# A change to a kernel

A Trainium2 kernel in raw Bass. Each change is traced through the code before it is run; then its result is given, and at the end why.

## The inputs

From the reference program:

~~~python
kernel_name = 'mk_decoder_postln_d2_seqx_r8_3e023a'
~~~

The reference program's inputs, by name, type and shape:

~~~text
x: float32 [4, 512, 128]
ctx_1024: float32 [4, 77, 128]
L0_attn_ln_gamma: float32 [128]
L0_attn_ln_beta: float32 [128]
L0_attn_Wq: float32 [128, 1024]
L0_attn_Wk: float32 [128, 1024]
L0_attn_Wv: float32 [128, 1024]
L0_attn_Wo: float32 [1024, 128]
L0_xattn_Wq: float32 [128, 1024]
L0_xattn_bq: float32 [1024]
L0_xattn_Wk: float32 [128, 1024]
L0_xattn_bk: float32 [1024]
L0_xattn_Wv: float32 [128, 1024]
L0_xattn_bv: float32 [1024]
L0_xattn_Wo: float32 [1024, 128]
L0_xattn_bo: float32 [128]
L0_xattn_ln_gamma: float32 [128]
L0_xattn_ln_beta: float32 [128]
L0_ffn_router_w: float32 [8, 128]
L0_ffn_w1: float32 [8, 512, 128]
L0_ffn_b1: float32 [8, 512]
L0_ffn_w2: float32 [8, 128, 512]
L0_ffn_b2: float32 [8, 128]
L1_attn_Wq: float32 [128, 1024]
L1_attn_Wk: float32 [128, 1024]
L1_attn_Wv: float32 [128, 1024]
L1_attn_Wg: float32 [128, 1024]
L1_attn_Wa: float32 [128, 16]
L1_attn_ba: float32 [16]
L1_attn_Wo: float32 [1024, 128]
L1_attn_gn_w: float32 [1024]
L1_attn_gn_b: float32 [1024]
L1_xattn_Wq: float32 [128, 512]
L1_xattn_Wk: float32 [128, 512]
L1_xattn_Wv: float32 [128, 512]
L1_xattn_Wo: float32 [512, 128]
L1_xattn_bo: float32 [128]
L1_ffn_Wr: float32 [128, 8]
L1_ffn_br: float32 [8]
L1_ffn_W1: float32 [8, 128, 256]
L1_ffn_b1: float32 [8, 256]
L1_ffn_W2: float32 [8, 256, 128]
L1_ffn_b2: float32 [8, 128]
~~~

## The kernel

This version passes the check below. Parts that the changes do not touch are left out, as marked.

~~~python
from contextlib import ExitStack
import concourse.bass as bass
from concourse import mybir
P = 128
ALU = mybir.AluOpType
ACT = mybir.ActivationFunctionType
AX = mybir.AxisListType.X
F32 = mybir.dt.float32
BF16 = mybir.dt.bfloat16
U32 = mybir.dt.uint32
F32R = mybir.dt.float32r
NB = 4
S = 512
NT = S // P
D = 128
DH = 64
C = 77
H = 16
NPAIR = H // 2
HX1 = 8
E = 8
FT0 = 4
FT1 = 2
EPS = 1e-5
UNITS = H * NT
PB, PC, PD, PE_, PF = 4, 8, 12, 16, 20
WORKS = 24
WORK = 27296
PW = H * C + P - C + 1
COLS = {}
# ... lines 31 to 35 left out
NCOLS = _n
ROWS = {"xg": (0, 128), "xb": (128, 256), "ba": (256, 272), "br": (272, 280)}
NROWS = 280
CONSTS = {"ident": (0, 128), "upto": (128, 256), "after": (256, 384), "block": (384, 512), "iota": (512, 520),
          "sel": (520, 536), "mask": (536, 1048), "heads": (1048, 1050)}
NCONSTS = 1050
def decoder(nc, T):
    with ExitStack() as ctx:
        def sb(name, shape, dt=F32):
            return ctx.enter_context(nc.sbuf_tensor(name, shape, dt))
        sems = {}
        def sem(name):
            if name not in sems:
                sems[name] = ctx.enter_context(nc.semaphore(name))
            return sems[name]
        bank = [ctx.enter_context(nc.psum_tensor(f"bank{i}", [P, S], F32)) for i in range(8)]
        x_all = sb("x_all", [P, NB * NT, D])
        xT_all = sb("xT_all", [P, NB, S])
        yT = sb("yT", [P, S])
        res = sb("res", [P, NT, D])
        OT = sb("OT", [P, NPAIR, S])
        W0 = sb("W0", [P, 8192])
# ... lines 58 to 72 left out
        with nc.sbuf_tensor("split", [P, 12 * S], F32R) as split:
            pass
        work = sb("work", [P, WORK])
        HALF = (slice(0, DH), slice(DH, P))
        def col(name, i=0):
            return cols[:, COLS[name][0] + i:COLS[name][0] + i + 1]
        ident = cst[:, 0:128]
        upto = cst[:, 128:256]
        after = cst[:, 256:384]
        block = cst[:, 384:512]
        iota = cst[:, 512:520]
        def carve(at, n, count=1):
            return [work[:, at + i * n:at + (i + 1) * n] for i in range(count)], at + n * count
        (xn,), a = carve(12 * S, S)
        xnT = [W1[:, 4096 + i * S:4096 + (i + 1) * S] for i in range(2)]
        q1A, q2A, k1A = ([split[:, (4 * i + j) * S:(4 * i + j + 1) * S] for j in range(4)] for i in range(3))
# ... lines 89 to 130 left out
        spl_m = sb("spl_m", [16, S], BF16)
        def v3(ap, n):
            return ap.rearrange("p (n k) -> p n k", n=n)
        wqA, wkA, wvA, woA = (W0[:, i * 1024:(i + 1) * 1024] for i in range(4))
        wqB, wkB, wvB, woB = (W1[:, i * 1024:(i + 1) * 1024] for i in range(4))
        w1C, w2C = W0[:, 0:4096], W0[:, 4096:8192]
        wqD, wkD, wvD, wgD, woD = (W1[:, i * 1024:(i + 1) * 1024] for i in range(5))
        wqE, wkE, wvE, woE = (W0[:, i * 512:(i + 1) * 512] for i in range(4))
        w1F, w2F = W1[:, 0:2048], W1[:, 2048:4096]
        ctxT = sb("ctxT", [P, NB * C])
        def out_w(ph):
            return {0: woA, 1: woB, 3: woD, 4: woE}[ph]
        def o_slot(w, p):
            if w // NB == 3:
                s = (8 * (w % NB) + p) % 12
                return OT[:, s, :] if s < 8 else oxD[s - 8]
            return OT[:, p, :]
        CROSS = {1: dict(n="B", w0=PB, np=NPAIR, wq=wqB, wk=wkB, wv=wvB, bias=True),
                 4: dict(n="E", w0=PE_, np=HX1 // 2, wq=wqE, wk=wkE, wv=wvE, bias=False)}
        MOE = {2: dict(n="C", w0=PC, ft=FT0, w1=w1C, w2=w2C, b1="b1_0", r=0, func=ACT.Gelu),
               5: dict(n="F", w0=PF, ft=FT1, w1=w1F, w2=w2F, b1="b1_1", r=1, func=ACT.Relu)}
        TAIL = {0: (10, 15, 16, 16, 22), 1: (1, 3, 4, 5, 8), 2: (3, 5, 6, 8, 11), 3: (4, 5, 6, 6, 7),
                4: (1, 3, 4, 5, 8), 5: (3, 5, 6, 8, 11)}
        def cross_tail(tail, w0, u):
            for b in range(NB - 1):
                k = u - 4 * b - 6
                if 0 <= k < 4:
                    for s in range(2 * k, 2 * k + 2):
                        tail(w0 + b, s)
        def tail_steps(w):
            if w // NB in (1, 4) and w % NB < NB - 1:
                return (0, 2, 4, 5, 6)
            return (0, 1, 2, 2, 3) if w == PD - 1 else TAIL[min((w + 1) // NB, 5)]
        def out_pieces(w):
            return 4 if w < NB - 1 else 1
        y_ready, yT_ready, yt_ready = sem("y_ready"), sem("yT_ready"), sem("yt_ready")
        x_ready, xTp_ready, xT_ready = sem("x_ready"), sem("xTp_ready"), sem("xT_ready")
        dve_chain, act_chain, pool_chain = sem("dve_chain"), sem("act_chain"), sem("pool_chain")
        dma_in = {k: sem("dma_" + k) for k in ("x", "small", "A", "B", "C", "D", "E", "F", "out")}
        consts_ready = sem("consts_ready")
        def loaded(eng, what, n=1):
            eng.wait_ge(dma_in[what], 16 * n)
        DMA_COUNT = {"x": 4, "small": 7, "A": 4, "B": 5, "C": 2, "D": 5, "E": 4, "F": 2}
        ENDS = {0: [("a_pv", 32), ("a_o", 32)],
# ... lines 175 to 178 left out
        def enter(eng, ph):
            for name, value in ENDS[ph - 1]:
                eng.wait_ge(sem(name), value)
        owner = {}
        where = {}
        def take(pe, i, reader, value):
            if i in owner:
                s, n = owner[i]
                pe.wait_ge(s, n)
            owner[i] = (reader, value)
            return bank[i]
        turn = [0]
        def take_next(pe, key, reader, value):
            i = 6 + turn[0] % 2
            turn[0] += 1
            where[key] = bank[i]
            return take(pe, i, reader, value)
        block_ctx = ctx.enter_context(nc.Block())
        @block_ctx.sync
        def _(sp):
            sp.dma_start(x_all[:, 0:4, :], T["x"][0].rearrange("(t p) d -> p t d", p=P)).then_inc(dma_in["x"], 16)
            sp.dma_start(cst[:, 0:520], T["consts"][:, 0:520]).then_inc(dma_in["small"], 16)
            sp.dma_start(work[:, 26000:26530], T["consts"][:, 520:1050]).then_inc(dma_in["small"], 16)
# ... lines 202 to 204 left out
            for b in range(1, NB):
                sp.dma_start(x_all[:, 4 * b:4 * b + 4, :], T["x"][b].rearrange("(t p) d -> p t d", p=P))\
                    .then_inc(dma_in["x"], 16)
            sp.dma_start(v3(woA, 8), T["L0_attn_Wo"].rearrange("(n p) d -> p n d", p=P)).then_inc(dma_in["A"], 16)
# ... lines 209 to 233 left out
            for b in range(NB):
                sp.wait_ge(x_ready, PF + b + 1)
                sp.dma_start(T["out"][b].rearrange("(t p) d -> p t d", p=P), x_all[:, 4 * b:4 * b + 4, :])\
                    .then_inc(dma_in["out"], 16)
            sp.wait_ge(dma_in["out"], 16 * NB)
        @block_ctx.tensor
        def _(pe):
            mm = nc.tensor.matmul
            def tail(w, s, last=False):
                ph = w // NB
                at = tail_steps(w)
                k, pieces = s - at[0], out_pieces(w)
                if 0 <= k < pieces and ph in (0, 1, 3, 4):
                    n = 4 if ph == 4 else 8
                    if k == 0:
                        pe.wait_ge(sem({0: "a_o", 1: "B_o", 3: "d_og", 4: "E_o"}[ph]), n * (w % NB + 1))
                        take_next(pe, ("y", w), yT_ready, w + 1)
                    for p in range(k * n // pieces, (k + 1) * n // pieces):
                        m = mm(where["y", w][:, :], out_w(ph)[:, p * P:(p + 1) * P], o_slot(w, p),
                               start=(p == 0), stop=(p == n - 1))
                    if k == pieces - 1:
                        m.then_inc(y_ready, 1)
                if s == at[1]:
                    pe.wait_ge(yT_ready, w + 1)
                    out = take_next(pe, ("yt", w), sem("sum_done"), w + 1)
                    for t in range(NT):
                        m = nc.tensor.transpose(out[:, t * P:(t + 1) * P], yT[:, t * P:(t + 1) * P], ident)
                    m.then_inc(yt_ready, 1)
                if s == at[4] and w < PF:
                    pe.wait_ge(x_ready, w + 1)
                    out = take_next(pe, ("xT", w), xT_ready, w + 1)
                    b = w % NB
                    for t in range(NT):
                        m = nc.tensor.transpose(out[:, t * P:(t + 1) * P], x_all[:, 4 * b + t, :], ident)
                    m.then_inc(xTp_ready, 1)
            def a_norm_T(b):
                pe.wait_ge(sem("a_xn"), b + 1)
                out = take_next(pe, ("a_xn", b), sem("a_xnT"), b + 1)
                for t in range(NT):
                    m = nc.tensor.transpose(out[:, t * P:(t + 1) * P], v3(xn, NT)[:, t, :], ident)
                m.then_inc(sem("a_xnp"), 1)
            def a_v(b, hf, t):
                n = 8 * b + 4 * hf + t
                pe.wait_ge(sem("a_xnT"), b + 1)
                out = take_next(pe, ("a_v", n), sem("a_vs"), n + 1)
                mm(out[:, :], xnT[b % 2][:, t * P:(t + 1) * P], wvA[:, hf * S:(hf + 1) * S], start=True, stop=True)\
                    .then_inc(sem("a_vp"), 1)
            def a_qk(g, w, ready, done):
                b, p = g // 8, g % 8
                pe.wait_ge(sem("a_xnT"), b + 1)
                out = take_next(pe, (ready, g), sem(done), g + 1)
                mm(out[:, :], w[:, p * P:(p + 1) * P], xnT[b % 2], start=True, stop=True).then_inc(sem(ready), 1)
            def a_scores(u):
                g, hh, t = u // 8, (u // 4) % 2, u % 4
                if u % 8 == 0:
                    pe.wait_ge(sem("a_qs"), g + 1)
                    pe.wait_ge(sem("a_qd"), g + 1)
                    pe.wait_ge(sem("a_ks"), g + 1)
                out = take(pe, u % 3, sem("a_e"), u + 1)
                i = 2 * (g % 2) + hh
                k = k1A[i]
                mm(out[:, :], q1A[i][:, t * P:(t + 1) * P], k, start=True, stop=False)
                mm(out[:, :], q2A[i][:, t * P:(t + 1) * P], k, start=False, stop=True).then_inc(sem("a_s"), 1)
            def a_turn(u):
                pe.wait_ge(sem("a_n"), u + 1)
                out = take(pe, 3 + u % 2, sem("a_pt"), u + 1)
                for k in range(NT):
                    m = nc.tensor.transpose(out[:, k * P:(k + 1) * P], pA[u % 5][:, k * P:(k + 1) * P], ident)
                m.then_inc(sem("a_t"), 1)
            def a_out(g, k):
                b, p = g // 8, g % 8
                if k == 0:
                    pe.wait_ge(sem("a_pt"), 8 * g + 8)
                    pe.wait_ge(sem("a_vs"), 8 * b + 4 * (p // 4) + 4)
                    take(pe, 5, sem("a_o"), g + 1)
                for hh in range(2):
                    m = mm(bank[5][hh * DH:(hh + 1) * DH, :], v3(vA[p // 4], NT)[:, k, (2 * (p % 4) + hh) * DH:(2 * (p % 4) + hh + 1) * DH],
                           v3(ptA[(2 * g + hh) % 4], NT)[:, k, :], start=(k == 0), stop=(k == NT - 1))
                if k == NT - 1:
                    m.then_inc(sem("a_pv"), 1)
            loaded(pe, "small", 7)
            loaded(pe, "A", 4)
            a_norm_T(0)
            a_qk(0, wkA, "a_kp", "a_ke")
            a_qk(0, wqA, "a_qp", "a_qe")
            for t in range(NT):
                a_v(0, 0, t)
            NU = NB * UNITS
            for u in range(NU + 9):
                b, s, g, j = u // UNITS, u % UNITS, u // 8, u % 8
                if u < NU:
                    if b:
                        tail(b - 1, s)
                    if s == 24 and b + 1 < NB:
                        a_norm_T(b + 1)
                    if j == 0 and g + 1 < 32:
                        a_qk(g + 1, wkA, "a_kp", "a_ke")
                    if j == 1 and g + 1 < 32:
                        a_qk(g + 1, wqA, "a_qp", "a_qe")
                    if 48 <= s < 56 and s % 2 and b + 1 < NB:
                        a_v(b + 1, 0, (s - 48) // 2)
                    if 16 <= s < 24 and s % 2:
                        a_v(b, 1, (s - 16) // 2)
                    a_scores(u)
                if 4 <= u < NU + 4:
                    a_turn(u - 4)
                if u >= 13:
                    h, k = divmod(u - 13, 8)
                    if k < NT and h < 32:
                        a_out(h, k)
            def cross_kv(c):
                n = c["n"]
                for p in range(c["np"]):
                    out = take_next(pe, (n + "k", p), sem(n + "_ks"), p + 1)
                    mm(out[:, 0:NB * C], c["wk"][:, p * P:(p + 1) * P], ctxT[:, :], start=True, stop=True)\
                        .then_inc(sem(n + "_kp"), 1)
                nh = c["np"] * P // S
                for i in range(NB * nh):
                    b, hf = i // nh, i % nh
                    out = take_next(pe, (n + "v", i), sem(n + "_vs"), i + 1)
                    mm(out[0:C, :], ctxT[:, b * C:(b + 1) * C], c["wv"][:, hf * S:(hf + 1) * S], start=True, stop=True)\
                        .then_inc(sem(n + "_vp"), 1)
            def cross_q(c, b):
                n, np_ = c["n"], c["np"]
                pe.wait_ge(xT_ready, c["w0"] - NB + b + 1)
                for p in range(np_):
                    k = np_ * b + p
                    out = take_next(pe, (n + "q", k), sem(n + "_qs"), k + 1)
                    mm(out[:, :], c["wq"][:, p * P:(p + 1) * P], xT_all[:, b, :], start=True, stop=True)\
                        .then_inc(sem(n + "_qp"), 1)
            def cross_scores(c, b, t):
# ... lines 365 to 370 left out
                for p in range(np_):
# ... lines 372 to 374 left out
                    m = mm(out[:, (p % 3) * 2 * C:(p % 3 + 1) * 2 * C],
                           v3(qTB, NPAIR)[:, p, t * P:(t + 1) * P], kd, start=True, stop=True)
                m.then_inc(sem(n + "_s"), 1)
            def cross_turn(c, b, t):
                n, np_ = c["n"], c["np"]
                u = NT * b + t
                nq = np_ * 2 // 4
                pe.wait_ge(sem(n + "_n"), u + 1)
                for q in range(nq):
                    k = nq * u + q
                    out = take(pe, 3 + k % 2, sem(n + "_pt"), k + 1)
                    for i in range(4):
                        h = 4 * q + i
                        m = nc.tensor.transpose(out[:, i * P:(i + 1) * P], pB[u % 3][:, h * C:h * C + P], ident)
                    m.then_inc(sem(n + "_t"), 1)
            def cross_out(c, b):
# ... lines 391 to 395 left out
                for p in range(np_):
                    k = np_ * b + p
                    out = take_next(pe, (n + "o", k), sem(n + "_o"), k + 1)
                    for hh in range(2):
                        h = 2 * p + hh
                        m = mm(out[hh * DH:(hh + 1) * DH, :], v3(vcB, NB)[:, b, h * DH:(h + 1) * DH],
                               v3(ptB, H)[:, h, :], start=True, stop=True)
                    m.then_inc(sem(n + "_pv"), 1)
            def cross(ph):
# ... lines 405 to 425 left out
            def moe_logits(m_, b):
                n, r = m_["n"], m_["r"]
                pe.wait_ge(xT_ready, m_["w0"] - NB + b + 1)
                out = take_next(pe, (n + "lg", b), sem(n + "_lg"), b + 1)
                for t in range(NT):
                    m = mm(out[:, t * E:(t + 1) * E], xT_all[:, b, t * P:(t + 1) * P], rw[:, r * E:(r + 1) * E],
                           start=True, stop=True)
                m.then_inc(sem(n + "_lgp"), 1)
            def moe_wT(m_, b):
                n = m_["n"]
                pe.wait_ge(sem(n + "_wt"), b + 1)
                out = take_next(pe, (n + "wT", b), sem(n + "_sel"), b + 1)
                for t in range(NT):
                    m = nc.tensor.transpose(out[0:E, t * P:(t + 1) * P], rt[:, 11, t, :], ident)
                m.then_inc(sem(n + "_wTp"), 1)
            def moe_h(m_, i):
                n, steps = m_["n"], E * m_["ft"]
                b, s = i // steps, i % steps
                pe.wait_ge(xT_ready, m_["w0"] - NB + b + 1)
                out = take(pe, i % 3, sem(n + "_h"), i + 1)
                mm(out[:, :], m_["w1"][:, s * P:(s + 1) * P], xT_all[:, b, :], start=True, stop=True)\
                    .then_inc(sem(n + "_hp"), 1)
# ... lines 448 to 452 left out
                def contract(i):
                    b, k = i // steps, i % steps
                    if k == 0:
                        take(pe, 5, yT_ready, m_["w0"] + b + 1)
                        mm(bank[5][:, :], b2[:, r, :], wT_C[0:E, (b % 2) * S:(b % 2 + 1) * S], start=True, stop=False)
                    pe.wait_ge(sem(n + "_hw"), i + 1)
                    m = mm(bank[5][:, :], m_["w2"][:, k * D:(k + 1) * D], hwC[i % 3], start=False, stop=(k == steps - 1))
                    if k == steps - 1:
                        m.then_inc(y_ready, 1)
                    else:
                        m.then_inc(sem(n + "_c"), 1)
# ... lines 464 to 486 left out
            def d_alpha(b):
                pe.wait_ge(xT_ready, PC + b + 1)
                out = take_next(pe, ("d_al", b), sem("d_z"), b + 1)
                for t in range(NT):
                    m = mm(out[:, t * H:(t + 1) * H], xT_all[:, b, t * P:(t + 1) * P], rw[:, 16:32], start=True, stop=True)
                m.then_inc(sem("d_al"), 1)
            def d_sums(b):
                pe.wait_ge(sem("d_sp"), b + 1)
                out = take_next(pe, ("d_LT", b), sem("d_lsel"), b + 1)
                for t in range(NT):
                    m = mm(out[0:H, t * P:(t + 1) * P], v3(spD[3], NT)[:, t, :], upto, start=True, stop=True)
                m.then_inc(sem("d_LT"), 1)
                out = take_next(pe, ("d_lc", b), sem("d_lcs"), b + 1)
                mm(out[:, 0:64], upto, spD[3], start=True, stop=True)
                mm(out[:, 64:128], after, spD[3], start=True, stop=True).then_inc(sem("d_lcp"), 1)
            def d_v(b, hf, t):
                n = 8 * b + 4 * hf + t
                out = take_next(pe, ("d_v", n), sem("d_vs"), n + 1)
                mm(out[:, :], xT_all[:, b, t * P:(t + 1) * P], wvD[:, hf * S:(hf + 1) * S], start=True, stop=True)\
                    .then_inc(sem("d_vp"), 1)
            def d_decays(g):
# ... lines 508 to 515 left out
                for hh in range(2):
                    out = take(pe, 1 - hh, sem("d_dm"), 2 * g + hh + 1)
                    mm(out[:, :], sel[:, 2 * p + hh:2 * p + hh + 1].to_broadcast([P, P]), lsel_b[b % 2],
                       start=True, stop=False)
                    mm(out[:, :], ident_b[:, :], mask[:, :], start=False, stop=True).then_inc(sem("d_la"), 1)
            def d_proj(g, i):
                b, p = g // 8, g % 8
                pe.wait_ge(xT_ready, PC + b + 1)
                reader = (sem("d_silu"), 2 * g + i + 1) if i < 2 else (sem("d_th"), g + 1)
                out = take_next(pe, ("d_p", g, i), *reader)
                mm(out[:, :], (wqD, wkD, wgD)[i][:, p * P:(p + 1) * P], xT_all[:, b, :], start=True, stop=True)\
                    .then_inc(sem("d_gp_" if i == 2 else "d_pp"), 1)
            def d_scores(g):
                pe.wait_ge(sem("d_qb"), g + 1)
                for c2 in range(2):
                    out = take(pe, 2 + c2, sem("d_at"), 2 * g + c2 + 1)
                    for c in (2 * c2, 2 * c2 + 1):
                        m = mm(out[:, (c % 2) * 256:(c % 2 + 1) * 256], kTD[g % 2][:, c * P:(c + 1) * P],
                               qbD[g % 2][:, c * 256:(c + 1) * 256], start=True, stop=True)
                    m.then_inc(sem("d_s"), 1)
            def d_kturn(g):
                pe.wait_ge(sem("d_silu"), 2 * g + 2)
                out = take(pe, 4, sem("d_kd"), g + 1)
                for c in range(NT):
                    m = nc.tensor.transpose(out[:, c * P:(c + 1) * P], kTD[g % 2][:, c * P:(c + 1) * P], ident)
                m.then_inc(sem("d_kt"), 1)
            def d_state(g):
                b, p = g // 8, g % 8
                pe.wait_ge(sem("d_kd"), g + 1)
                pe.wait_ge(sem("d_vs"), 8 * b + 4 * (p // 4) + 4)
                out = take(pe, 4, sem("d_st"), g + 1)
                for c in range(NT - 1):
                    m = mm(out[:, c * P:(c + 1) * P], kdD[g % 2][:, c * P:(c + 1) * P],
                           v3(vD[p // 4], NT)[:, c, (p % 4) * P:(p % 4 + 1) * P], start=True, stop=True)
                m.then_inc(sem("d_dl"), 1)
# ... lines 551 to 566 left out
            def d_mean(k, i):
                pe.wait_ge(sem("d_gs"), 2 * k + i + 1)
                out = take_next(pe, ("d_gn", 2 * k + i), sem("d_gr"), 2 * k + i + 1)
                src = gnD[0][:, 4 * (k % 2):4 * (k % 2) + 4] if i == 0 else gnD[2][:, 0:4]
                mm(out[:, 0:4], block, src, start=True, stop=True).then_inc(sem("d_gp"), 1)
            def phase_d():
                loaded(pe, "D", DMA_COUNT["D"])
# ... lines 574 to 621 left out
        def _(act):
            A = nc.scalar.activation
            chain = [0]
            def link(ins):
                chain[0] += 1
                ins.then_inc(act_chain, 1)
                act.wait_ge(act_chain, chain[0])
            def tail(w, s):
                ph, b = w // NB, w % NB
                at = tail_steps(w)
                if s == at[0] + out_pieces(w) - 1:
                    act.wait_ge(y_ready, w + 1)
                    if w:
                        act.wait_ge(yt_ready, w)
                    src = bank[5] if ph in (2, 5) else where["y", w]
                    if ph in (1, 4):
                        A(yT[:, :], src[:, :], ACT.Identity, bias=col("bo0" if ph == 1 else "bo1")).then_inc(yT_ready, 1)
                    else:
                        A(yT[:, :], src[:, :], ACT.Copy).then_inc(yT_ready, 1)
                if s == at[4] and w < PF:
                    act.wait_ge(xTp_ready, w + 1)
                    A(xT_all[:, b, :], where["xT", w][:, :], ACT.Copy).then_inc(xT_ready, 1)
            def a_norm_T(b):
                act.wait_ge(sem("a_xnp"), b + 1)
                if b >= 2:
                    act.wait_ge(sem("a_kp"), 8 * (b - 1))
                    act.wait_ge(sem("a_vp"), 8 * (b - 1))
                A(xnT[b % 2], where["a_xn", b][:, :], ACT.Identity, bias=col("ln_b"), scale=col("ln_g"))\
                    .then_inc(sem("a_xnT"), 1)
            def a_v(b, hf, t):
                n = 8 * b + 4 * hf + t
                act.wait_ge(sem("a_vp"), n + 1)
                if b and t == 0:
                    act.wait_ge(sem("a_pv"), 8 * b - 8 + 4 * hf + 4)
                A(v3(vA[hf], NT)[:, t, :], where["a_v", n][:, :], ACT.Copy).then_inc(sem("a_vs"), 1)
            def a_evac(g, proj, dst, free, done, scale):
                act.wait_ge(sem(proj), g + 1)
                if g:
                    act.wait_ge(sem(free), g)
                A(dst, where[proj, g][:, :], ACT.Copy, scale=scale).then_inc(sem(done), 1)
            def a_k(g):
                a_evac(g, "a_kp", ktA, "a_ks", "a_ke", 1.0)
            def a_q(g):
                if g:
                    act.wait_ge(sem("a_qd"), g)
                a_evac(g, "a_qp", qtA, "a_qs", "a_qe", 0.125)
            def a_qdup(g, hh):
                act.wait_ge(sem("a_qe"), g + 1)
                if g >= 2:
                    act.wait_ge(sem("a_s"), 8 * (g - 1))
                m = A(q2A[2 * (g % 2) + hh][HALF[1 - hh], :], qtA[HALF[hh], :], ACT.Copy)
                if hh:
                    m.then_inc(sem("a_qd"), 1)
            def a_exp(u):
                act.wait_ge(sem("a_mx"), u + 1)
                if u >= 5:
                    act.wait_ge(sem("a_t"), u - 4)
                A(pA[u % 5], bank[u % 3][:, :], ACT.Exp, bias=nmax[:, u % 8:u % 8 + 1],
                  accum_out=rsum[0][:, u % 8:u % 8 + 1]).then_inc(sem("a_e"), 1)
            def a_pt(u):
                h = u // 4
                act.wait_ge(sem("a_t"), u + 1)
                if u >= 16 and u % 8 == 0:
                    act.wait_ge(sem("a_pv"), u // 8 - 1)
                A(v3(ptA[h % 4], NT)[:, :, (u % 4) * P:(u % 4 + 1) * P], v3(bank[3 + u % 2][:, :], NT), ACT.Copy)\
                    .then_inc(sem("a_pt"), 1)
            loaded(act, "small", 7)
            a_norm_T(0)
            a_k(0)
            a_q(0)
            a_qdup(0, 0)
            a_qdup(0, 1)
            for t in range(NT):
                a_v(0, 0, t)
            NU = NB * UNITS
            for u in range(NU + 4):
                b, s, g, j = u // UNITS, u % UNITS, u // 8, u % 8
                if u < NU:
                    if b:
                        tail(b - 1, s)
                    if s == 24 and b + 1 < NB:
                        a_norm_T(b + 1)
                    if 48 <= s < 56 and s % 2 and b + 1 < NB:
                        a_v(b + 1, 0, (s - 48) // 2)
                    if 16 <= s < 24 and s % 2:
                        a_v(b, 1, (s - 16) // 2)
                    a_exp(u)
                    if g + 1 < 32:
                        if j == 0:
                            a_k(g + 1)
                        if j == 1:
                            a_q(g + 1)
                        if j in (3, 4):
                            a_qdup(g + 1, j - 3)
                if u >= 4:
                    a_pt(u - 4)
            def cross_v(c):
                n = c["n"]
                nh = c["np"] * P // S
                act.wait_ge(sem(n + "_zero"), 2)
                for i in range(NB * nh):
                    act.wait_ge(sem(n + "_vp"), i + 1)
                    b, hf = i // nh, i % nh
                    A(v3(vcB, NB)[0:C, b, hf * S:(hf + 1) * S], where[n + "v", i][0:C, :], ACT.Copy)\
                        .then_inc(sem(n + "_vs"), 1)
            def cross_q(c, b):
# ... lines 728 to 730 left out
                for p in range(np_):
                    k = np_ * b + p
                    act.wait_ge(sem(n + "_qp"), k + 1)
                    src = where[n + "q", k][:, :]
                    if c["bias"]:
                        i = A(v3(qTB, NPAIR)[:, p, :], src, ACT.Identity, bias=col("bq", p))
                    else:
                        i = A(v3(qTB, NPAIR)[:, p, :], src, ACT.Copy)
                    i.then_inc(sem(n + "_qs"), 1)
            def cross_exp(c, b, t):
                n = c["n"]
                u = NT * b + t
                hs = 2 * c["np"]
                act.wait_ge(sem(n + "_sub"), u + 1)
                p = pB[u % 3][:, 0:hs * C]
                A(p, p, ACT.Exp, scale=0.125).then_inc(sem(n + "_e"), 1)
            def cross_pt(c, b, t):
                n = c["n"]
                nq = c["np"] * 2 // 4
                u = NT * b + t
                if t == 0 and b:
                    act.wait_ge(sem(n + "_pv"), c["np"] * b)
                for q in range(nq):
                    k = nq * u + q
                    act.wait_ge(sem(n + "_t"), k + 1)
                    A(v3(ptB, H)[:, 4 * q:4 * q + 4, t * P:(t + 1) * P], v3(bank[3 + k % 2][:, :], NT), ACT.Copy)\
                        .then_inc(sem(n + "_pt"), 1)
# ... lines 758 to 778 left out
            def moe_exp(m_, b):
                n = m_["n"]
                act.wait_ge(sem(n + "_d"), b + 1)
                if n == "C":
                    A(lnv[:, 4, :], lnv[:, 3, :], ACT.Exp).then_inc(sem(n + "_e"), 1)
                else:
                    A(rt[:, 2, :, :], rt[:, 1, :, :], ACT.Exp).then_inc(sem(n + "_e"), 1)
# ... lines 786 to 800 left out
            def d_softplus(b):
                act.wait_ge(sem("d_az"), b + 1)
                link(A(spD[2], spD[1], ACT.Exp, scale=-1.0))
                A(spD[2], spD[2], ACT.Ln, bias=1.0).then_inc(sem("d_ln"), 1)
            def d_kdec(b):
                act.wait_ge(sem("d_lcs"), b + 1)
                if b >= 2:
                    act.wait_ge(sem("d_kd"), 8 * (b - 1))
                A(kdecD[b % 2], lcD[b % 2][:, 64:128], ACT.Exp, scale=-1.0).then_inc(sem("d_kdec"), 1)
            def d_v(b, hf, t):
                n = 8 * b + 4 * hf + t
                act.wait_ge(sem("d_vp"), n + 1)
                if b and t == 0:
                    act.wait_ge(sem("d_pv"), 8 * b - 8 + 4 * hf + 4)
                A(v3(vD[hf], NT)[:, t, :], where["d_v", n][:, :], ACT.Copy).then_inc(sem("d_vs"), 1)
# ... lines 816 to 833 left out
            def d_tanh(g, i):
                src = where["d_p", g, i][:, :]
                if i < 2:
                    act.wait_ge(sem("d_pp"), 2 * g + i + 1)
                    if g:
                        act.wait_ge(sem("d_silu"), 2 * g - 1 + i)
                    A(tqD[i], src, ACT.Tanh, scale=0.5).then_inc(sem("d_tq"), 1)
                else:
                    act.wait_ge(sem("d_gp_"), g + 1)
                    if g >= 8:
                        act.wait_ge(sem("d_og"), g - 7)
                    A(thD[g % 8], src, ACT.Tanh, scale=0.5).then_inc(sem("d_th"), 1)
            def d_o(g):
                act.wait_ge(sem("d_pv"), g + 1)
                act.wait_ge(sem("d_bs"), g + 1)
                if g >= 12:
                    act.wait_ge(y_ready, PD + (g - 12) // 8 + 1)
                elif g == 0:
                    act.wait_ge(y_ready, PB + 4)
                A(o_slot(PD + g // 8, g % 8), bank[5][:, :], ACT.Copy).then_inc(sem("d_o"), 1)
# ... lines 854 to 890 left out
            for s in range(32):
                tail(WORKS - 1, s)
        @block_ctx.vector
        def _(dve):
            V = nc.vector
            chain = [0]
            def link(ins):
                chain[0] += 1
                ins.then_inc(dve_chain, 1)
                dve.wait_ge(dve_chain, chain[0])
            def ln_stats(src):
                for t in range(NT):
                    i = V.bn_stats(bn[:, t, :], src[:, t, :])
                link(i)
                for t in range(NT):
                    i = V.bn_aggr(mv[:, t, :], bn[:, t, :])
                link(i)
                link(V.tensor_scalar(lnv[:, 0, :], mv[:, :, 1], EPS, None, ALU.add))
            def rsqrt(var, tmp, y):
                link(V.tensor_scalar(tmp.bitcast(U32), var.bitcast(U32), 1, None, ALU.logical_shift_right))
                link(V.tensor_scalar(y.bitcast(U32), tmp.bitcast(U32), -1.0, 1597463007.0, ALU.mult, ALU.add))
                for _ in range(4):
                    link(V.tensor_tensor(tmp, y, y, ALU.mult))
                    link(V.scalar_tensor_tensor(out=tmp, in0=tmp, scalar=-0.5, in1=var, op0=ALU.mult, op1=ALU.mult))
                    link(V.scalar_tensor_tensor(out=y, in0=tmp, scalar=1.5, in1=y, op0=ALU.add, op1=ALU.mult))
            def ln_apply(src, dst):
                rsqrt(lnv[:, 0, :], lnv[:, 2, :], lnv[:, 1, :])
                for t in range(NT):
                    i = V.tensor_scalar(dst[:, t, :], src[:, t, :], mv[:, t, 0:1], lnv[:, 1, t:t + 1],
                                        ALU.subtract, ALU.mult)
                return i
            def tail(w, s):
                ph, b = w // NB, w % NB
                at = tail_steps(w)
                x = x_all[:, 4 * b:4 * b + 4, :]
                if s == at[1]:
                    dve.wait_ge(yt_ready, w + 1)
                    V.tensor_tensor(res[:, :, :], x, v3(where["yt", w][:, :], NT), ALU.add).then_inc(sem("sum_done"), 1)
                    dve.wait_ge(sem("sum_done"), w + 1)
                    ln_stats(res)
                if ph == 1:
                    if s == at[2]:
                        link(ln_apply(res, res))
                        g, bb = (rows[:, ROWS[k][0]:ROWS[k][1]].unsqueeze(1).to_broadcast([P, NT, D]) for k in ("xg", "xb"))
                        link(V.tensor_tensor(res[:, :, :], res[:, :, :], g, ALU.mult))
                        link(V.tensor_tensor(res[:, :, :], res[:, :, :], bb, ALU.add))
                        link(V.tensor_tensor(res[:, :, :], res[:, :, :], x, ALU.add))
                        ln_stats(res)
                    if s == at[3]:
                        ln_apply(res, x).then_inc(x_ready, 1)
                elif s == at[2]:
                    ln_apply(res, x).then_inc(x_ready, 1)
            def split_rows(src, n, dst):
                link(V.tensor_copy(dst[0:n, :], src))
                link(V.tensor_tensor(spl_r[0:n, :], src, dst[0:n, :], ALU.subtract))
                link(V.tensor_copy(spl_m[0:n, :], spl_r[0:n, :]))
                V.tensor_copy(dst[32:32 + n, :], spl_m[0:n, :])
                return V.tensor_tensor(dst[64:64 + n, :], spl_r[0:n, :], spl_m[0:n, :], ALU.subtract)
            def a_split(g, step):
                for hh in range(2):
                    i, own, other = 2 * (g % 2) + hh, HALF[hh], HALF[1 - hh]
                    if step == 1:
                        if hh == 0:
                            dve.wait_ge(sem("a_ke"), g + 1)
                            if g >= 2:
                                dve.wait_ge(sem("a_s"), 8 * (g - 1))
                        m = V.tensor_copy(k1A[i][own, :], ktA[own, :])
                    if step == 2:
                        m = V.tensor_tensor(k1A[i][other, :], ktA[own, :], k1A[i][own, :].bitcast(F32), ALU.subtract)
                    if step == 3:
                        if hh == 0:
                            dve.wait_ge(sem("a_qe"), g + 1)
                        m = V.tensor_copy(q1A[i][own, :], qtA[own, :])
                    if step == 4 + hh:
                        m = V.tensor_tensor(q2A[i][own, :], qtA[own, :], q1A[i][own, :].bitcast(F32), ALU.subtract)
                    if step == 6:
                        m = V.tensor_copy(q1A[i][other, :], q2A[i][own, :].bitcast(F32))
                if step == 2:
                    m.then_inc(sem("a_ks"), 1)
                elif step == 6:
                    m.then_inc(sem("a_qs"), 1)
                elif step != 4:
                    link(m)
            def a_max(u):
                dve.wait_ge(sem("a_s"), u + 1)
                if u >= 8:
                    dve.wait_ge(sem("a_e"), u - 7)
                V.tensor_reduce(nmax[:, u % 8:u % 8 + 1], bank[u % 3][:, :], AX, ALU.max, negate=True)\
                    .then_inc(sem("a_mx"), 1)
            def a_norm(u):
                r = slice(u % 8, u % 8 + 1)
                dve.wait_ge(sem("a_e"), u + 1)
                if u >= 8:
                    dve.wait_ge(sem("a_n"), u - 7)
                V.reciprocal(rsum[1][:, r], rsum[0][:, r]).then_inc(sem("a_r"), 1)
            def a_o(g):
                b = g // 8
                dve.wait_ge(sem("a_pv"), g + 1)
                if b and g % 8 == 0:
                    dve.wait_ge(y_ready, b)
                V.tensor_copy(OT[:, g % 8, :], bank[5][:, :]).then_inc(sem("a_o"), 1)
            loaded(dve, "small", 7)
            V.tensor_copy(ident_b[:, :], ident)
            V.tensor_copy(sel[:, :], work[:, 26000:26016])
            V.tensor_copy(heads[:, :], work[:, 26528:26530])
            V.tensor_copy(mask[:, :], work[:, 26016:26528]).then_inc(consts_ready, 1)
            loaded(dve, "x", 4)
            ln_stats(x_all[:, 0:4, :])
            ln_apply(x_all[:, 0:4, :], v3(xn, NT)).then_inc(sem("a_xn"), 1)
            for step in range(1, 7):
                a_split(0, step)
            NU = NB * UNITS
            for u in range(NU + 1):
                b, s, g, j = u // UNITS, u % UNITS, u // 8, u % 8
                if u < NU:
                    if b:
                        tail(b - 1, s)
                    if b + 1 < NB and s == 22:
                        ln_stats(x_all[:, 4 * b + 4:4 * b + 8, :])
                    if b + 1 < NB and s == 23:
                        dve.wait_ge(sem("a_xnp"), b + 1)
                        ln_apply(x_all[:, 4 * b + 4:4 * b + 8, :], v3(xn, NT)).then_inc(sem("a_xn"), 1)
                    a_max(u)
                if 1 <= u < NU + 1:
                    a_norm(u - 1)
                if 1 <= j <= 6 and g + 1 < 32:
                    a_split(g + 1, j)
                if j == 1 and g >= 2:
                    a_o(g - 2)
            a_o(30)
            a_o(31)
            def cross_k(c):
                n = c["n"]
                dve.wait_ge(sem(n + "_zero"), 1)
                kd = kdB.rearrange("p (q b h c) -> p q b h c", q=NPAIR, b=NB, h=2)
                for p in range(c["np"]):
                    dve.wait_ge(sem(n + "_kp"), p + 1)
                    src = where[n + "k", p]
                    for hh in range(2):
                        r = slice(hh * DH, (hh + 1) * DH)
                        s_ = src[r, 0:NB * C].rearrange("p (b c) -> p b c", b=NB)
                        if c["bias"]:
                            i = V.tensor_scalar(kd[r, p, :, hh, :], s_, col("bk", p)[r, :], None, ALU.add)
                        else:
                            i = V.tensor_copy(kd[r, p, :, hh, :], s_)
                    i.then_inc(sem(n + "_ks"), 1)
            def cross_sub(c, b, t):
                n, np_ = c["n"], c["np"]
                u = NT * b + t
                dve.wait_ge(sem(n + "_s"), u + 1)
# ... lines 1041 to 1051 left out
            def cross_norm(c, b, t):
                n, hs = c["n"], 2 * c["np"]
                u = NT * b + t
                dve.wait_ge(sem(n + "_e"), u + 1)
                p = v3(pB[u % 3][:, 0:hs * C], hs)
                if u < 3:
                    dve.wait_ge(sem(n + "_zero"), 3)
                link(V.tensor_reduce(statB[2][:, 0:hs], p, AX, ALU.add))
                link(V.reciprocal(statB[3][:, 0:hs], statB[2][:, 0:hs]))
                V.tensor_tensor(p, p, statB[3][:, 0:hs].unsqueeze(2).to_broadcast([P, hs, C]), ALU.mult)\
                    .then_inc(sem(n + "_n"), 1)
            def cross_o(c, b):
# ... lines 1064 to 1066 left out
                for p in range(np_):
                    k = np_ * b + p
                    dve.wait_ge(sem(n + "_pv"), k + 1)
                    src = where[n + "o", k][:, :]
                    if c["bias"]:
                        i = V.tensor_scalar(OT[:, p, :], src, col("bv", p), None, ALU.add)
                    else:
                        i = V.tensor_copy(OT[:, p, :], src)
                    i.then_inc(sem(n + "_o"), 1)
            def cross(ph):
# ... lines 1077 to 1094 left out
            def bc(ap):
                return ap.to_broadcast([P, 4, 8])
            def moe_route1(m_, b):
                n = m_["n"]
                dve.wait_ge(sem(n + "_lgp"), b + 1)
                lg = rt[:, 0, :, :]
                src = v3(where[n + "lg", b][:, 0:4 * E], 4)
                if n == "C":
                    V.tensor_copy(lg, src).then_inc(sem(n + "_lg"), 1)
                    dve.wait_ge(sem(n + "_lg"), b + 1)
                    for t in range(NT):
# ... lines 1106 to 1112 left out
                else:
                    br = rows[:, ROWS["br"][0]:ROWS["br"][1]].unsqueeze(1).to_broadcast([P, 4, 8])
                    V.tensor_tensor(lg, src, br, ALU.add).then_inc(sem(n + "_lg"), 1)
                    dve.wait_ge(sem(n + "_lg"), b + 1)
                    link(V.tensor_reduce(rt[:, 3, :, 0], lg, AX, ALU.max))
# ... lines 1118 to 1147 left out
            def moe_route3(m_, b):
                n = m_["n"]
                dve.wait_ge(sem(n + "_wTp"), b + 1)
                src = where[n + "wT", b][0:E, :]
                V.tensor_copy(wT_C[0:E, (b % 2) * S:(b % 2 + 1) * S], src)
                if n == "C":
                    dve.wait_ge(sem("C_zero"), 1)
                split_rows(src, E, wsel_b[b % 2]).then_inc(sem(n + "_sel"), 1)
            def moe(ph):
                m_ = MOE[ph]
# ... lines 1158 to 1182 left out
            def d_z(b):
                dve.wait_ge(sem("d_al"), b + 1)
                ba = rows[:, ROWS["ba"][0]:ROWS["ba"][1]].unsqueeze(1).to_broadcast([P, NT, H])
                V.tensor_tensor(v3(spD[0], NT), v3(where["d_al", b][:, 0:64], NT), ba, ALU.add).then_inc(sem("d_z"), 1)
                dve.wait_ge(sem("d_z"), b + 1)
                link(V.tensor_scalar(spD[1], spD[0], -1.0, None, ALU.mult))
                V.tensor_tensor(spD[1], spD[1], spD[0], ALU.max).then_inc(sem("d_az"), 1)
            def d_sp(b):
                dve.wait_ge(sem("d_ln"), b + 1)
                V.scalar_tensor_tensor(out=spD[3], in0=spD[0], scalar=0.0, in1=spD[2], op0=ALU.max, op1=ALU.add)\
                    .then_inc(sem("d_sp"), 1)
            def d_lsel(b):
                dve.wait_ge(sem("d_LT"), b + 1)
                split_rows(where["d_LT", b][0:H, :], H, lsel_b[b % 2]).then_inc(sem("d_lsel"), 1)
                dve.wait_ge(sem("d_lcp"), b + 1)
                V.tensor_copy(lcD[b % 2], where["d_lc", b][:, 0:128]).then_inc(sem("d_lcs"), 1)
            def d_silu(g, i):
                dve.wait_ge(sem("d_tq"), 2 * g + i + 1)
                if g >= 2:
                    dve.wait_ge(sem("d_s"), 2 * (g - 1))
                    if i:
                        dve.wait_ge(sem("d_kt"), g - 1)
                    else:
                        dve.wait_ge(sem("d_qe"), g - 1)
                th = tqD[i]
                out = qTD[g % 2] if i == 0 else kTD[g % 2]
                V.scalar_tensor_tensor(out=out, in0=th, scalar=1.0, in1=where["d_p", g, i][:, :],
                                       op0=ALU.add, op1=ALU.mult).then_inc(sem("d_silu"), 1)
            def d_kd(g):
                b, p = g // 8, g % 8
                dve.wait_ge(sem("d_kt"), g + 1)
                dve.wait_ge(sem("d_kdec"), b + 1)
                if g >= 2:
                    dve.wait_ge(sem("d_dl"), g - 1)
                kdec = v3(kdecD[b % 2], NT)[:, :, 2 * p:2 * p + 2].unsqueeze(3).to_broadcast([P, NT, 2, DH])
                V.tensor_tensor(kdD[g % 2].rearrange("p (c h d) -> p c h d", c=NT, h=2),
                                bank[4][:, :].rearrange("p (c h d) -> p c h d", c=NT, h=2), kdec, ALU.mult)\
                    .then_inc(sem("d_kd"), 1)
            def d_at(g):
                dve.wait_ge(sem("d_dm"), 2 * g + 2)
                if g >= 3:
                    dve.wait_ge(sem("d_pv"), g - 2)
                for c2 in range(2):
                    dve.wait_ge(sem("d_s"), 2 * g + c2 + 1)
                    r = slice(c2 * S, (c2 + 1) * S)
                    V.scalar_tensor_tensor(out=atD[g % 3][:, r], in0=bank[2 + c2][:, :], scalar=0.25, in1=dmD[g % 2][:, r],
                                           op0=ALU.mult, op1=ALU.mult).then_inc(sem("d_at"), 1)
# ... lines 1230 to 1259 left out
            def d_spread(k):
                dve.wait_ge(sem("d_gp"), 2 * k + 1)
                dve.wait_ge(sem("d_gs"), 2 * k + 1)
                V.tensor_copy(gnD[7][:, 0:4], where["d_gn", 2 * k][:, 0:4]).then_inc(sem("d_gr"), 1)
                dve.wait_ge(sem("d_gr"), 2 * k + 1)
                r = slice(4 * (k % 2), 4 * (k % 2) + 4)
                link(V.tensor_tensor(gnD[2][:, 0:4], gnD[0][:, r], gnD[7][:, 0:4], ALU.subtract))
                link(V.tensor_tensor(gnD[2][:, 0:4], gnD[2][:, 0:4], gnD[2][:, 0:4], ALU.mult))
                V.tensor_tensor(gnD[2][:, 0:4], gnD[2][:, 0:4], gnD[1][:, r], ALU.add).then_inc(sem("d_gs"), 1)
            def d_gate(k):
# ... lines 1270 to 1276 left out
                A_, B_ = gnD[6][:, 12:16], gnD[5][:, 8:12]
# ... lines 1278 to 1329 left out
        def _(pool):
            G = nc.gpsimd
            chain = [0]
            def link(ins):
                chain[0] += 1
                ins.then_inc(pool_chain, 1)
                pool.wait_ge(pool_chain, chain[0])
# ... lines 1337 to 1382 left out
def kernel(**inputs):
# ... lines 1384 to 1386 left out
    I = {k: np.asarray(v) for k, v in inputs.items()}
    def by_partition(v, n):
        return v.reshape(n, P).T
# ... lines 1390 to 1412 left out
    c[:, 536:1048] = np.tile((i[:, None] > i[None, :]) * 1e30, (1, NT))
# ... lines 1414 to 1416 left out
    T = {}
    feed = {}
    for k, a in arrays.items():
        a = np.ascontiguousarray(a)
        feed[f"in_{k}"] = a
        T[k] = nc.dram_tensor(f"in_{k}", a.shape, mybir.dt.from_np(a.dtype), kind="ExternalInput").ap()
    T["out"] = nc.dram_tensor("out_0", (NB, S, D), F32, kind="ExternalOutput").ap()
# ... lines 1424 to 1427 left out
~~~

## The check

Each version is built for the chip and then run in the instruction-level simulator with its race detector on. The run must end, and the outputs must be finite and agree with the reference within bounds. A version can fail by a data race, a semaphore race, a deadlock, NaN or inf, wrong values, a read of memory that it has not written, or a refusal by the build. The simulator fills memory that was never written with NaN and refuses most reads of bytes that still belong to an earlier tile.

## Change 1, to the kernel above

~~~diff
--- before.py
+++ after.py
@@ -149,7 +149,7 @@
                  4: dict(n="E", w0=PE_, np=HX1 // 2, wq=wqE, wk=wkE, wv=wvE, bias=False)}
         MOE = {2: dict(n="C", w0=PC, ft=FT0, w1=w1C, w2=w2C, b1="b1_0", r=0, func=ACT.Gelu),
                5: dict(n="F", w0=PF, ft=FT1, w1=w1F, w2=w2F, b1="b1_1", r=1, func=ACT.Relu)}
-        TAIL = {0: (10, 15, 16, 16, 22), 1: (1, 3, 4, 5, 8), 2: (3, 5, 6, 8, 11), 3: (4, 5, 6, 6, 7),
+        TAIL = {0: (10, 14, 17, 17, 22), 1: (1, 3, 4, 5, 8), 2: (3, 5, 6, 8, 11), 3: (4, 5, 6, 6, 7),
                 4: (1, 3, 4, 5, 8), 5: (3, 5, 6, 8, 11)}
         def cross_tail(tail, w0, u):
             for b in range(NB - 1):
@@ -324,7 +324,7 @@
                 if u < NU:
                     if b:
                         tail(b - 1, s)
-                    if s == 24 and b + 1 < NB:
+                    if s == 26 and b + 1 < NB:
                         a_norm_T(b + 1)
                     if j == 0 and g + 1 < 32:
                         a_qk(g + 1, wkA, "a_kp", "a_ke")
@@ -699,7 +699,7 @@
                 if u < NU:
                     if b:
                         tail(b - 1, s)
-                    if s == 24 and b + 1 < NB:
+                    if s == 26 and b + 1 < NB:
                         a_norm_T(b + 1)
                     if 48 <= s < 56 and s % 2 and b + 1 < NB:
                         a_v(b + 1, 0, (s - 48) // 2)
@@ -909,12 +909,15 @@
             def rsqrt(var, tmp, y):
                 link(V.tensor_scalar(tmp.bitcast(U32), var.bitcast(U32), 1, None, ALU.logical_shift_right))
                 link(V.tensor_scalar(y.bitcast(U32), tmp.bitcast(U32), -1.0, 1597463007.0, ALU.mult, ALU.add))
-                for _ in range(4):
+                for _ in range(3):
                     link(V.tensor_tensor(tmp, y, y, ALU.mult))
                     link(V.scalar_tensor_tensor(out=tmp, in0=tmp, scalar=-0.5, in1=var, op0=ALU.mult, op1=ALU.mult))
                     link(V.scalar_tensor_tensor(out=y, in0=tmp, scalar=1.5, in1=y, op0=ALU.add, op1=ALU.mult))
-            def ln_apply(src, dst):
+            def ln_rstd():
                 rsqrt(lnv[:, 0, :], lnv[:, 2, :], lnv[:, 1, :])
+            def ln_apply(src, dst, rstd=True):
+                if rstd:
+                    ln_rstd()
                 for t in range(NT):
                     i = V.tensor_scalar(dst[:, t, :], src[:, t, :], mv[:, t, 0:1], lnv[:, 1, t:t + 1],
                                         ALU.subtract, ALU.mult)
@@ -926,9 +929,18 @@
                 if s == at[1]:
                     dve.wait_ge(yt_ready, w + 1)
                     V.tensor_tensor(res[:, :, :], x, v3(where["yt", w][:, :], NT), ALU.add).then_inc(sem("sum_done"), 1)
-                    dve.wait_ge(sem("sum_done"), w + 1)
-                    ln_stats(res)
-                if ph == 1:
+                    if w >= NB - 1:
+                        dve.wait_ge(sem("sum_done"), w + 1)
+                        ln_stats(res)
+                if w < NB - 1:
+                    if s == at[1] + 1:
+                        dve.wait_ge(sem("sum_done"), w + 1)
+                        ln_stats(res)
+                    if s == at[1] + 2:
+                        ln_rstd()
+                    if s == at[2]:
+                        ln_apply(res, x, rstd=False).then_inc(x_ready, 1)
+                elif ph == 1:
                     if s == at[2]:
                         link(ln_apply(res, res))
                         g, bb = (rows[:, ROWS[k][0]:ROWS[k][1]].unsqueeze(1).to_broadcast([P, NT, D]) for k in ("xg", "xb"))
@@ -1002,21 +1014,24 @@
             NU = NB * UNITS
             for u in range(NU + 1):
                 b, s, g, j = u // UNITS, u % UNITS, u // 8, u % 8
+                if u >= 1:
+                    a_norm(u - 1)
+                if u < NU:
+                    a_max(u)
+                if j == 1 and g >= 2:
+                    a_o(g - 2)
+                if 1 <= j <= 6 and g + 1 < 32:
+                    a_split(g + 1, j)
                 if u < NU:
                     if b:
                         tail(b - 1, s)
                     if b + 1 < NB and s == 22:
                         ln_stats(x_all[:, 4 * b + 4:4 * b + 8, :])
                     if b + 1 < NB and s == 23:
+                        ln_rstd()
+                    if b + 1 < NB and s == 24:
                         dve.wait_ge(sem("a_xnp"), b + 1)
-                        ln_apply(x_all[:, 4 * b + 4:4 * b + 8, :], v3(xn, NT)).then_inc(sem("a_xn"), 1)
-                    a_max(u)
-                if 1 <= u < NU + 1:
-                    a_norm(u - 1)
-                if 1 <= j <= 6 and g + 1 < 32:
-                    a_split(g + 1, j)
-                if j == 1 and g >= 2:
-                    a_o(g - 2)
+                        ln_apply(x_all[:, 4 * b + 4:4 * b + 8, :], v3(xn, NT), rstd=False).then_inc(sem("a_xn"), 1)
             a_o(30)
             a_o(31)
             def cross_k(c):
~~~

### Trace

1. Hunks in order.
 - TAIL[0] goes from (10, 15, 16, 16, 22) to (10, 14, 17, 17, 22). It moves steps for the works whose tails run in phase A, with banks 6/7, `yT`, `res` and `x_all`.
 - PE and ACT: `a_norm_T(b + 1)` moves from s 24 to s 26 (`xn`, `xnT`, `a_xn`, `a_xnp`, `a_xnT`).
 - `rsqrt` runs three Newton rounds. `ln_rstd` is split out, and `ln_apply` takes `rstd=True` (`lnv`, `mv`).
 - DVE `tail`: for w < 3, stats at at[1]+1, `ln_rstd` at at[1]+2 and apply at at[2].
 - DVE main loop: the order becomes `a_norm(u-1)`, `a_max(u)`, `a_o`, `a_split`, tail, then the x norm at s 22, 23 and 24.

2. Which works use TAIL[0]? `TAIL[min((w + 1) // NB, 5)]` gives index 0 for w = 0, 1, 2, and w = 3 gives (4)//4 = 1. The new branch tests `w < NB - 1`, the same set. For w = 3, `if w >= NB - 1` keeps the wait and `ln_stats` at at[1]. It then falls to `elif s == at[2]` with `rstd` defaulting to True. For w = 0 the steps are 14 add, 15 stats, 16 rstd, 17 apply. No step is skipped, because `tail(b - 1, s)` is called for every s from 0 to 63.

3. Do the y pieces still precede the transpose at 14? `out_pieces` is 4, so pieces run at s = 10, 11, 12, 13 and `y_ready` rises at 13. ACT's test `s == at[0] + out_pieces(w) - 1` is 13, so `yT_ready` comes before `a_exp` of unit 13. PE at 14 does `pe.wait_ge(yT_ready, w + 1)`, then the transposes. Each source lies earlier in its own queue, so 14 is the earliest step that works, and it holds.

4. Rotation of banks 6/7 on PE, s 8 to 26 with b ≥ 1: k(8), q(9), y(10), yt(14), k(16), q(17), v(17), v(19), v(21), xT(22), v(23), k(24), q(25), norm(26). No take falls between 10 and 13, so y keeps its bank through its pieces.
 q(17) reuses yt's bank and waits on `sum_done` w+1, which DVE raises in unit 14 after `a_max(14)`. That needs `a_s` 14, from PE unit 14. No loop.
 norm(26) reuses k(24)'s bank and waits on `a_ke`, raised by ACT in unit 24. v(17) reuses k(16)'s bank, and ACT's `a_k` for it follows `a_exp(16)`. The earlier unit always supplies the count.

5. Does the new DVE order deadlock? `a_norm(u-1)` now blocks `a_max(u)` with `dve.wait_ge(sem("a_e"), u)`. `a_exp(u-1)` needs `a_mx` ≥ u, raised by `a_max(u-1)` one trip earlier. It also needs `a_t` ≥ u-5, from `a_turn(u-6)` on PE unit u-2, which needs `a_n` from an `a_r` that DVE gave at trip u-5. First trips: u = 0 runs only `a_max(0)`; u = 1 waits `a_e` ≥ 1, which needs `a_mx` ≥ 1 from trip 0. Last: u = NU = 256 runs `a_norm(255)`, j is 0, and nothing else fires.
 What precedes `a_exp(u-1)` on ACT? The tail at 13 waits on PE unit 13. The tail at 22 waits on `xTp_ready` from PE unit 22, which waits on `x_ready` from DVE unit 17. `a_norm_T` at 26 waits on PE unit 26, which waits on `a_xn` from DVE unit 24. Each is reached before DVE blocks on the exp concerned, so no cycle forms. Pool's lines are left out, but the thresholds it meets, `a_r` and `a_n`, keep their lag.

6. `a_o(g-2)` before `a_split` at j = 1. It waits `a_pv` ≥ g-1, raised at PE unit 16 + 8(g-2) = 8g, one unit before. For the last head pair of batch w this is s = 9, before PE's `a_o` wait at s = 10. `a_o` with g % 8 == 0 waits `y_ready` ≥ b; group 8 is copied at u = 81, s = 17 of batch 1, while `y_ready` 1 comes at s = 13. So `OT` is not overwritten early, and bank 5 is released in the same order.

7. `a_split` waits: step 1 at u = 8g+1 waits `a_ke`, from ACT after `a_exp(8g)`; step 3 at j = 3 waits `a_qe`, from ACT after `a_exp(8g+1)`. Both exps have `a_max` trips behind them. Step 6 at j = 6 gives `a_qs`, needed by PE at the next j = 0. The internal links are untouched.

8. Could `rsum` or `nmax` be overwritten? `a_exp(u)` writes `rsum[0]` slot u % 8 after `a_mx` u+1. `a_max(u)` now follows `a_norm(u-1)`, so `a_norm(u-8)` is even further behind. `nmax` keeps `dve.wait_ge(sem("a_e"), u - 7)`. The order is tighter than before.

9. Are `mv` and `lnv` shared between spread steps? Tail stats live from 15 to 17, and x stats from 22 to 24. Between them only `a_norm`, `a_max`, `a_o` and `a_split` run, and none names `bn`, `mv` or `lnv`. The intervals do not overlap, in batch 1 or in batch 3 (where `b + 1 < NB` is false).
 Read-after-write needs a wait: the Trainium skill states under the Vector engine that the drain does not make a same-engine read safe. `ln_stats` ends in `link(...)`, and `ln_rstd` ends in a linked `scalar_tensor_tensor`, so the apply reads settled values. `res` is written at 14 and `dve.wait_ge(sem("sum_done"), w + 1)` at 15 precedes the stats. When `ln_stats` at 22 rewrites `mv`, the `bn_aggr` comes after a linked `bn_stats` behind the apply, on a strict FIFO queue.

10. `xn`: DVE writes it at 24 after `dve.wait_ge(sem("a_xnp"), b + 1)`, which is PE's last read of the old `xn`. PE reads it at 26 after `a_xn` b+2. `xnT` of batch b+1 is first used at s 49 by `a_v` and at 56 by `a_qk`, both behind ACT's 26. Moving to 26 leaves 23 units.

11. x written at 17 gives `x_ready`; PE transposes at 22 after `pe.wait_ge(x_ready, w + 1)`. The sum at 14 and the apply are the tail's DVE accesses of that x slice. Increments stay in the order w = 0, 1, 2, then 3 in phase B, whose `cross` lines are partly left out but whose TAIL[1] is unchanged.

12. Are three Newton rounds enough? The start is off by about 3.4e-2. Each round gives about 1.5 e²: 1.8e-3, 4.7e-6, then about 3e-11, below fp32 resolution. Rounding of the magic constant in fp32 adds about 1e-5 to the start only. Values agree to rounding, and other callers of `rsqrt` gain the same accuracy.

13. Legality: no new operand shape, dtype or memory appears; the same calls are regrouped. `ln_rstd` is defined before `ln_apply` calls it.

14. Weighing. No fault was found. The riskiest new arrangement is the DVE queue blocking on `a_e` before `a_max(u)`; it is closed by `a_max(u-1)` standing one trip earlier. Next is the split of stats, rstd and apply over shared `lnv`, closed by the links and the disjoint step ranges. What remains is the unseen Pool code. The forecast is a pass.

Verdict before the run: it passes the check (chance of passing: 90 in 100).

### Result

The version passed the check.

## Why change 1 passed

A near version failed with a data race:

~~~text
RaceCondition: Single-core race (core 0)
WRITE(OT) without proper synchronization with prior op WRITE(OT) which is DVE instruction #1038, but this WRITE is only synchronized with DVE instructions through #1036.
Prior Instruction I-13960 : DVE TensorCopy wait:S[a_pv]>=31 out=[dt.float32@OT_set+3072:[[4096, 128], [1, 512]]] in=[dt.float32@bank5_set:[[512, 128], [1, 512]]]  update:S[a_o]++1
Current Instruction I-13962 : DVE TensorCopy wait:S[a_pv]>=31 out=[dt.float32@OT_set+3072:[[4096, 128], [1, 512]]] in=[dt.float32@bank5_set:[[512, 128], [1, 512]]]  update:S[a_o]++1
~~~

From that version to this one:

~~~diff
--- before.py
+++ after.py
@@ -1019,5 +1019,5 @@
                 if u < NU:
                     a_max(u)
-                if j == 0 and g >= 2:
+                if j == 1 and g >= 2:
                     a_o(g - 2)
                 if 1 <= j <= 6 and g + 1 < 32:
~~~

`a_o` must copy each head pair once, and the end of the loop is where that could break. The loop runs `for u in range(NU + 1)`, so the last trip is u = 256 with g = 32, j = 0. `if j == 1 and g >= 2:` skips that trip. Its last firing is u = 249, g = 31, `a_o(29)`, and the two calls after the loop, `a_o(30)` and `a_o(31)`, finish the set.

With `j == 0` the near version fires at u = 256 as well: `a_o(30)` in the loop and `a_o(30)` again below it. The message shows this pair. Both instructions wait `S[a_pv]>=31`, which is g + 1 for g = 30, and both write offset 3072 = 6 × 512, slot 30 % 8. The second write is ordered with DVE only through #1036, while the first is #1038. The wait on `a_pv` is met already and orders nothing between the two.

The rule, from the message, is that two DVE writes of the same bytes need a wait or an explicit drain between them. From the code, the duplicate would also lift `a_o` one count early, so `("a_o", 32)` could be met before `a_o(31)` lands; not run.

The moved `a_norm` before `a_max` also holds: the `a_exp` that raises `a_e` for unit u-1 waits on `a_max(u-1)`, one trip earlier, and on `a_t` of an older unit.

On a chip. No chip run of this version is shown, and a pass in the simulator leaves that open.

The trace in hindsight. The forecast was right. Step 5 decided the near version's point when it took the last trip: "u = NU = 256 runs `a_norm(255)`, j is 0, and nothing else fires". Step 6 recounts correctly: `a_pv` for pair g-2 comes at PE unit 8g, the copy at 8g+1, and pair 8 at u = 81. It did not say that the calls after the loop complete the set exactly once. No step on which the verdict rests is false. Step 3's "14 is the earliest step that works" is a guess that its argument does not show. Step 5 rests on left-out Pool lines and step 11 partly on left-out `cross` lines. The pass settles, for the simulator, the doubts over deadlock, the split `lnv` use and three Newton rounds.

To carry over. When a guarded call in a loop with an extra drain trip is moved or its condition edited, evaluate the guard on that last trip and count it together with the calls after the loop, so that each index is issued exactly once.
